# A change to a kernel

A Trainium2 kernel in raw Bass for eight cores. Each change is traced through the code before it is run; then its result is given, and at the end why.

## The inputs

From the reference program:

~~~python
kernel_name = 'mk_adaln_d1_jaxref_2048_d534ad'
def setup_inputs(seed: int = 0):
    np.random.seed(seed)
    _w = jnp.asarray
    def _L0_attn_setup():
        import jax, jax.numpy as jnp
        import numpy as np
        B, S, DIM = (2, 2048, 2048)
        NUM_HEADS, HEAD_DIM, KV_PER = (16, 128, 1)
        NUM_KV = NUM_HEADS * KV_PER
        QKV_OUT = (NUM_HEADS + 2 * NUM_KV) * HEAD_DIM
        key = jax.random.key(seed)
        k1, k2, k3 = jax.random.split(key, 3)
        x = jax.random.normal(k1, (B, S, DIM), dtype=jnp.float32)
        w_qkv = jax.random.normal(k2, (DIM, QKV_OUT), dtype=jnp.float32) * DIM ** (-0.5)
        w_out = jax.random.normal(k3, (NUM_HEADS * HEAD_DIM, DIM), dtype=jnp.float32) * (NUM_HEADS * HEAD_DIM) ** (-0.5)
        return {'x': x, 'w_qkv': w_qkv, 'w_out': w_out}
    _L0_attn_in = _L0_attn_setup()
    def _L0_ffn_setup():
        import jax, jax.numpy as jnp
        import numpy as np
        BLOCK_SIZE = 128
        TOP_K = 16
        key = jax.random.key(seed)
        ks = jax.random.split(key, 6)
        B, S, D = (4, 2048, 2048)
        I, R, NB = (8192, 128, 64)
        s = lambda k, shape, fan_in: jax.random.normal(k, shape, jnp.float32) * (1.0 / np.sqrt(fan_in))
        return {'x': jax.random.normal(ks[0], (B, S, D), jnp.float32), 'gate_w': s(ks[1], (I, D), D), 'up_w': s(ks[2], (I, D), D), 'down_w': s(ks[3], (D, I), I), 'router_w1': s(ks[4], (R, D), D), 'router_w2': s(ks[5], (NB, R), R)}
    _L0_ffn_in = _L0_ffn_setup()
    _L0_c = _w((lambda *s: np.random.randn(*s).astype(np.float32) * 0.05)(8, 2048))
    _L0_wmod = _w((lambda *s: np.random.randn(*s).astype(np.float32) * 0.05)(2048, 6 * 2048) * (2048 ** -0.5))
    _d = {
        "L0_attn_x": _L0_attn_in["x"],
        "L0_attn_w_qkv": _L0_attn_in["w_qkv"],
        "L0_attn_w_out": _L0_attn_in["w_out"],
        "L0_ffn_gate_w": _L0_ffn_in["gate_w"],
        "L0_ffn_up_w": _L0_ffn_in["up_w"],
        "L0_ffn_down_w": _L0_ffn_in["down_w"],
        "L0_ffn_router_w1": _L0_ffn_in["router_w1"],
        "L0_ffn_router_w2": _L0_ffn_in["router_w2"],
        "L0_c": _L0_c,
        "L0_wmod": _L0_wmod,
    }
    _x0 = _d["L0_attn_x"]
    _d["L0_attn_x"] = jax.random.normal(jax.random.fold_in(jax.random.key(seed), 1), (8, 2048, 2048), dtype=_x0.dtype)
    del _x0
    return _d
~~~

## The kernel

This version passes the check below.

~~~python
import numpy as np
import concourse.bass as bass
import concourse.mybir as mybir
from concourse.bass_utils import run_bass_kernel_spmd
F32 = mybir.dt.float32
BF16 = mybir.dt.bfloat16
AF = mybir.ActivationFunctionType
OP = mybir.AluOpType
AX = mybir.AxisListType.X
S, D, NT, NDC, H, I, NB = 2048, 2048, 16, 16, 16, 8192, 64
EXP_BIAS = -12.0
QK_SCALE = 1.0 / 128.0 ** 0.5
NSLOT = H * 32
GRP = 8
NGRP = NB // GRP
class Chain:
    def __init__(self, e, sem):
        self.e, self.sem, self.n = e, sem, 0
    def step(self, ins):
        ins.then_inc(self.sem, 1)
        self.n += 1
    def last(self):
        if self.n:
            self.e.wait_ge(self.sem, self.n)
class Fills:
    def __init__(self):
        self.v, self.q, self.k, self.tr = {}, {}, {}, {}
        self.n = 0
        for s in range(4):
            for t in range(4):
                self.v[0, 4 * s + t] = self.take()
            self.q[0, s] = self.take()
            self.k[0, s] = self.take()
        for s in range(NSLOT):
            if self.has_tr(s):
                self.tr[self.tr_of(s)] = self.take()
            if s % 2 == 0:
                f = self.at(s)
                if f:
                    kind, a, b = f
                    {"v": self.v, "q": self.q, "k": self.k}[kind][a, b] = self.take()
        self.tr[63] = self.take()
    def take(self):
        self.n += 1
        return self.n - 1
    @staticmethod
    def has_tr(s):
        return s % 8 == 2 and s >= 10
    @staticmethod
    def tr_of(s):
        return (s - 10) // 8
    @staticmethod
    def at(s):
        h, r = divmod(s, 32)
        j = r // 2
        if h < 14:
            if j % 2 == 0:
                return "v", h // 2 + 1, (h % 2) * 8 + j // 2
            j //= 2
        elif h == 15 or j >= 8:
            return None
        return ("q" if j < 4 else "k"), h + 1, j % 4
    def w_last(self, w):
        return (self.q if w % 2 == 0 else self.k)[w // 2, 3]
FILL = Fills()
def ffn_round(r):
    first = ((0, 0), (0, 1), (0, 2), (1, 0), (1, 1), (1, 2), (0, 3), (1, 3))
    return first[r] if r < 8 else divmod(r, 4)
BLOCK_END = {}
for _r in range(4 * NB):
    BLOCK_END[ffn_round(_r)[0]] = _r
def build_nc():
    nc = bass.Bass("TRN2", target_bir_lowering=False)
    x_hbm = nc.dram_tensor("x", [S, D], F32, kind="ExternalInput").ap()
    c_h = nc.dram_tensor("c", [1, D], F32, kind="ExternalInput").ap()
    wmod_h = nc.dram_tensor("wmod", [6 * D, D], F32, kind="ExternalInput").ap()
    wqk_h = nc.dram_tensor("wqk", [H * 2 * 128, D], F32, kind="ExternalInput").ap()
    wv_h = nc.dram_tensor("wv", [8 * 128, 2 * D], F32, kind="ExternalInput").ap()
    wout_h = nc.dram_tensor("w_out", [4 * 128, 8192], F32, kind="ExternalInput").ap()
    wgu_h = nc.dram_tensor("wgu", [I, 2 * D], F32, kind="ExternalInput").ap()
    wd_h = nc.dram_tensor("wd", [I, D], F32, kind="ExternalInput").ap()
    r1_h = nc.dram_tensor("r1T", [128, D], F32, kind="ExternalInput").ap()
    r2_h = nc.dram_tensor("r2T", [128, NB], F32, kind="ExternalInput").ap()
    y_hbm = nc.dram_tensor("y", [S, D], F32, kind="ExternalOutput").ap()
    acc_h = nc.dram_tensor("acc", [S, D], F32, kind="Internal").ap()
    vec_h = nc.dram_tensor("vec", [2, D], F32, kind="Internal").ap()
    maskT_h = nc.dram_tensor("maskT", [NB, S], BF16, kind="Internal").ap()
    def alloc(name, shape, dt):
        return nc.alloc_sbuf_tensor(name, shape, dt).ap()
    ident = alloc("ident", [128, 128], BF16)
    identf = alloc("identf", [128, 128], F32)
    r2T = alloc("r2T_sb", [128, NB], F32)
    modv = alloc("modv", [128, 96], F32)
    parts = alloc("parts", [128, 256], F32)
    ca1 = alloc("ca1", [128, 16], F32)
    cb1 = alloc("cb1", [128, 16], F32)
    gcol = alloc("gcol", [128, 32], F32)
    gtmp = alloc("gtmp", [128, 32], F32)
    bnst = alloc("bnst", [128, 24], F32)
    mv = alloc("mv", [128, 32], F32)
    lnt = alloc("lnt", [128, 8], F32)
    rstd = alloc("rstd", [128, 16], F32)
    nmr = alloc("nmr", [128, 16], F32)
    inv4 = alloc("inv4", [128, 8], F32)
    m8 = alloc("m8", [128, 8], F32)
    R1 = alloc("R1", [128, 32768], BF16)
    R2 = alloc("R2", [128, 32768], BF16)
    M = alloc("M", [128, 37952], BF16)
    PS = nc.alloc_psum_tensor("PS", [128, 4096], F32).ap()
    def bank(i):
        return PS[:, 512 * i:512 * (i + 1)]
    def bankb(i):
        return bank(i).bitcast(BF16)
    def mb(byte, n):
        return M[:, byte // 2:byte // 2 + n]
    def mf(byte, n):
        return M[:, byte // 2:byte // 2 + 2 * n].bitcast(F32)
    hT = R1.rearrange("p (c t) -> p c t", c=16)
    combT = R2.rearrange("p (c t) -> p c t", c=16)
    h2T = combT
    x_a = [R2[:, 4096 * j:4096 * (j + 1)].bitcast(F32) for j in range(8)]
    pt = [mb(2048 * j, 1024) for j in range(2)]
    qT = [mb(4096 + 8192 * j, 2048) for j in range(2)]
    kT = [mb(8192 + 8192 * j, 2048) for j in range(2)]
    vv = [mb(20480 + 8256 * j, 4128).rearrange("p (t h j) -> p t h j", t=16, h=2) for j in range(2)]
    cst = [mb(36992 + 1024 * j, 512) for j in range(2)]
    wqk = [mb(39040 + 4096 * j, 2048).rearrange("p (c j) -> p c j", c=16) for j in range(3)]
    wv = [mb(51328 + 8192 * j, 4096).rearrange("p (c j) -> p c j", c=16) for j in range(2)]
    wm = [mb(67712 + 1024 * j, 512) for j in range(4)]
    silu_rep = mb(71808, 2048)
    wm_p = [mb(4096 + 4096 * j, 2048) for j in range(8)]
    c_rep = x_a[7]
    xs = [mf(b, 2048) for b in (51328, 59520, 4096, 20480, 12288)]
    ga_rep = mf(39040, 2048)
    lo = [mb(47232 + 1024 * j, 512) for j in range(4)]
    f32b = [mf(2048 * j, 512) for j in range(2)]
    r1f = xs[4]
    r1hi = mb(67712, 2048).rearrange("p (c j) -> p c j", c=16)
    r1lo = mb(71808, 2048).rearrange("p (c j) -> p c j", c=16)
    rr = mf(32832, 512)
    lg = mf(34880, 256)
    lz = mf(35904, 64)
    lz2 = mf(36160, 64)
    mask_tm = mb(36416, 256)
    mask_fm = mb(36928, 512)[0:64, :]
    wo = [R1[:, 8192 * j:8192 * (j + 1)].rearrange("p (c j) -> p c j", c=16) for j in range(4)]
    gu = [R1[:, 4096 * j:4096 * (j + 1)].rearrange("p (a c j) -> p a c j", a=2, c=16) for j in range(3)]
    hid = R1[:, 16384:32768].rearrange("p (b t) -> p b t", b=GRP)
    mrep = [mb(39040 + 1024 * j, 512) for j in range(8)]
    sil = [mb(28736 + 1024 * j, 512) for j in range(2)]
    um = [mb(30784 + 1024 * j, 512) for j in range(2)]
    wd = [mb(b + 4096 * j, 2048) for b in (4096, 51328) for j in range(4)]
    ys = [mf(20480, 2048), R1[:, 12288:16384].bitcast(F32), mf(67712, 2048)]
    gb_rep = [mf(0, 1024), mf(47232, 1024)]
    def sem(name):
        return nc.alloc_semaphore(name)
    s_gi, s_mk4 = sem("gp_init"), sem("mask_part")
    s_con, s_one, s_c, s_r2 = sem("con"), sem("ones"), sem("c_in"), sem("r2_in")
    s_dv = sem("dve_step")
    s_silu = sem("silu_c")
    s_wmp = [sem(f"wmp_in{j}") for j in range(8)]
    s_wm = [sem(f"wm_in{j}") for j in range(4)]
    s_mod, s_ca1, s_stt = sem("mod"), sem("ca1"), sem("mod_piece")
    s_xa = [sem(f"x_in{j}") for j in range(8)]
    s_var, s_rt, s_ln, s_xh = sem("ln_var"), sem("ln_root"), sem("ln_stat"), sem("xhat")
    s_t, s_ta, s_td = sem("x_tr"), sem("x_ev_act"), sem("x_ev_dve")
    s_wqk = [sem(f"wqk_in{j}") for j in range(3)]
    s_wv = [sem(f"wv_in{j}") for j in range(2)]
    s_u, s_ue = sem("fill_mm"), sem("fill_ev")
    s_s, s_exp, s_pv, s_cst = sem("s_mm"), sem("exp"), sem("pv_mm"), sem("norm")
    s_gc, s_vec, s_ga, s_gb = sem("gate_cols"), sem("vec_out"), sem("ga_in"), sem("gb_in")
    s_cb1 = sem("cb1")
    s_wo = [sem(f"wo_in{j}") for j in range(4)]
    s_r1, s_r1s = sem("r1_in"), sem("r1_split")
    s_op, s_x1 = sem("op_mm"), sem("x1")
    s_xs = [sem(f"xs_in{j}") for j in range(5)]
    s_xo = [sem(f"x1_out{j}") for j in range(5)]
    s_var2, s_rt2, s_ln2, s_xh2 = sem("ln2_var"), sem("ln2_root"), sem("ln2_stat"), sem("xhat2")
    s_t2, s_f, s_hi, s_lo = sem("h2_tr"), sem("h2_f32"), sem("h2_hi"), sem("h2_lo")
    s_z, s_rr, s_lg, s_mk = sem("rz_mm"), sem("rr"), sem("lg_mm"), sem("mask")
    s_mt, s_mf, s_mo = sem("mask_tr"), sem("mask_fm"), sem("mask_out")
    s_mr = [sem(f"mrep_in{j}") for j in range(8)]
    s_gu = [sem(f"gu_in{j}") for j in range(3)]
    s_wd = [sem(f"wd_in{j}") for j in range(8)]
    s_g, s_up, s_si, s_um, s_hid = sem("g_mm"), sem("u_mm"), sem("silu"), sem("um"), sem("hid")
    s_dn, s_y = sem("dn_mm"), sem("y_add")
    s_yi = [sem(f"y_in{j}") for j in range(3)]
    s_yo = [sem(f"y_out{j}") for j in range(3)]
    def pe_fill(e, u, kind, a, b, first, last):
        dst = bank(6 + u % 2)
        if first == 0:
            if u >= 2:
                e.wait_ge(s_ue, u - 1)
            if kind == "v":
                e.wait_ge(s_wv[a % 2], 16 * (a // 2 + 1))
            else:
                w = 2 * a + (kind == "k")
                e.wait_ge(s_wqk[w % 3], 16 * (w // 3 + 1))
        for dc in range(first, last):
            if kind == "v":
                mm = e.matmul(dst[:, 0:256], hT[:, dc, b * 128:(b + 1) * 128], wv[a % 2][:, dc, :],
                              start=(dc == 0), stop=(dc == 15))
            else:
                w = 2 * a + (kind == "k")
                mm = e.matmul(dst, wqk[w % 3][:, dc, :], hT[:, dc, b * 512:(b + 1) * 512],
                              start=(dc == 0), stop=(dc == 15))
        if last == 16:
            mm.then_inc(s_u, 1)
    def pe_head_tr(e, qi):
        u = FILL.tr[qi]
        e.wait_ge(s_ue, u - 1)
        e.wait_ge(s_cst, qi + 1)
        for st in range(4):
            mm = e.matmul(bankb(6 + u % 2)[:, st * 128:(st + 1) * 128],
                          cst[qi % 2][:, st * 128:(st + 1) * 128], ident,
                          start=(st == 0), stop=(st == 3), is_transpose=True)
        mm.then_inc(s_u, 1)
    def pe_x_tr(e, t, strip, dc):
        if t >= 4:
            e.wait_ge(s_ta if t % 2 == 0 else s_td, (t - 4) // 2 + 1)
        for k in range(4):
            i = 4 * strip + k
            if dc == 0:
                e.wait_ge(s_xh, i + 1)
            mm = e.matmul(bank(t % 4)[:, k * 128:(k + 1) * 128], x_a[i % 8][:, dc * 128:(dc + 1) * 128],
                          identf, start=(k == 0), stop=(k == 3), is_transpose=True)
        mm.then_inc(s_t, 1)
    def pe_scores(e, s):
        h, r = divmod(s, 32)
        q, g = divmod(r, 8)
        if s >= 2:
            e.wait_ge(s_exp, s - 1)
        if r == 0:
            e.wait_ge(s_ue, FILL.q[h, 3] + 1)
        if q == 0 and g % 2 == 0:
            e.wait_ge(s_ue, FILL.k[h, g // 2] + 1)
        for k in range(2):
            t = 2 * g + k
            mm = e.matmul(bank(2 * (s % 2) + k), kT[h % 2][:, t * 128:(t + 1) * 128],
                          qT[h % 2][:, q * 512:(q + 1) * 512], start=True, stop=True)
        mm.then_inc(s_s, 1)
    def pe_values(e, s):
        h, r = divmod(s, 32)
        q, g = divmod(r, 8)
        if s % 64 == 0:
            e.wait_ge(s_ue, FILL.v[h // 2, 15] + 1)
        if g == 0 and s:
            e.wait_ge(s_cst, s // 8)
        e.wait_ge(s_exp, s + 1)
        for k in range(2):
            for st in range(4):
                mm = e.matmul(bank(4 + st // 2)[:, (st % 2) * 129:(st % 2) * 129 + 129],
                              pt[s % 2][:, k * 512 + st * 128:k * 512 + (st + 1) * 128],
                              vv[(h // 2) % 2][:, 2 * g + k, h % 2, :],
                              start=(g == 0 and k == 0 and st % 2 == 0), stop=(g == 7 and k == 1),
                              skip_group_check=True)
        mm.then_inc(s_pv, 1)
    def pe_h2_tr(e, s, dc):
        t = 16 * s + dc
        if t >= 2:
            e.wait_ge(s_hi, t - 1)
        else:
            e.wait_ge(s_cst, 64)
        for k in range(4):
            i = 4 * s + k
            if dc == 0:
                e.wait_ge(s_xh2, i + 1)
            mm = e.matmul(bank(4 + t % 2)[:, k * 128:(k + 1) * 128], xs[i % 5][:, dc * 128:(dc + 1) * 128],
                          identf, start=(k == 0), stop=(k == 3), is_transpose=True)
        mm.then_inc(s_t2, 1)
        if dc >= 2:
            pe_router(e, s, dc - 2)
        if dc == 15:
            pe_router(e, s, 14)
            pe_router(e, s, 15)
    def pe_router(e, s, dc):
        t = 16 * s + dc
        if dc == 0:
            if s == 0:
                e.wait_ge(s_r1s, 2)
                e.wait_ge(s_ue, FILL.n)
            else:
                e.wait_ge(s_mf, s)
        e.wait_ge(s_hi, t + 1)
        hi_v = h2T[:, dc, s * 512:(s + 1) * 512]
        e.matmul(bank(6), r1hi[:, dc, :], hi_v, start=(dc == 0), stop=False)
        e.matmul(bank(6), r1lo[:, dc, :], hi_v, start=False, stop=False)
        e.wait_ge(s_lo, t + 1)
        e.matmul(bank(6), r1hi[:, dc, :], lo[t % 4], start=False, stop=(dc == 15)).then_inc(s_z, 1)
    def pe_logits(e, s):
        e.wait_ge(s_rr, s + 1)
        if s == 0:
            e.wait_ge(s_r2, 16)
            e.wait_ge(s_ue, FILL.n)
        else:
            e.wait_ge(s_mk, s)
        for tt in range(4):
            mm = e.matmul(bank(7)[:, tt * 64:(tt + 1) * 64], rr[:, tt * 128:(tt + 1) * 128], r2T,
                          start=True, stop=True, skip_group_check=True)
        mm.then_inc(s_lg, 1)
    def pe_mask_tr(e, s):
        e.wait_ge(s_mk, s + 1)
        for tt in range(4):
            mm = e.matmul(bankb(6)[0:64, tt * 128:(tt + 1) * 128], mask_tm[:, tt * 64:(tt + 1) * 64], ident,
                          start=(tt == 0), stop=(tt == 3), is_transpose=True)
        mm.then_inc(s_mt, 1)
    def pe(e):
        e.wait_ge(s_con, 4)
        t = 0
        for dc in range(NDC):
            for strip in range(2):
                pe_x_tr(e, t, strip, dc)
                t += 1
        u = 0
        for strip in range(4):
            if strip >= 2:
                for dc in range(NDC):
                    pe_x_tr(e, t, strip, dc)
                    t += 1
            done = (32, 32, 48, 64)[strip]
            e.wait_ge(s_ta, done // 2)
            e.wait_ge(s_td, done // 2)
            for k in range(4):
                pe_fill(e, u + k, "v", 0, 4 * strip + k, 0, 16)
            pe_fill(e, u + 4, "q", 0, strip, 0, 16)
            pe_fill(e, u + 5, "k", 0, strip, 0, 16)
            u += 6
        e.wait_ge(s_one, 2)
        pe_scores(e, 0)
        for s in range(NSLOT):
            if s + 1 < NSLOT:
                pe_scores(e, s + 1)
            if FILL.has_tr(s):
                pe_head_tr(e, FILL.tr_of(s))
            f = FILL.at(s - s % 2)
            if f:
                kind, a, b = f
                tile = {"v": FILL.v, "q": FILL.q, "k": FILL.k}[kind][a, b]
                pe_fill(e, tile, kind, a, b, 8 * (s % 2), 8 * (s % 2) + 8)
            pe_values(e, s)
        for i in range(NT):
            for n in range(4):
                k = 4 * i + n
                if k >= 4:
                    e.wait_ge(s_x1, k - 3)
                else:
                    e.wait_ge(s_exp, NSLOT)
                    e.wait_ge(s_wo[n], 16)
                if i % 4 == 0 and n == 0:
                    e.wait_ge(s_ue, FILL.tr[60 + i // 4] + 1)
                for c in range(16):
                    mm = e.matmul(bank(k % 4), combT[:, c, i * 128:(i + 1) * 128], wo[n][:, c, :],
                                  start=(c == 0), stop=(c == 15))
                mm.then_inc(s_op, 1)
                if k == 0:
                    pe_head_tr(e, 63)
                if i >= 4:
                    s = (i - 4) // 4
                    if i % 4 == 0 and n >= 2:
                        for dc in range(8 * n - 16, 8 * n - 8):
                            pe_h2_tr(e, s, dc)
                    if i % 4 == 1 and n == 0:
                        pe_logits(e, s)
                    if i % 4 == 1 and n == 3:
                        pe_mask_tr(e, s)
        for G in range(NGRP):
            for r in range(32 * G, 32 * G + 32):
                b, strip = ffn_round(r)
                if r < 2:
                    e.wait_ge(s_x1, 61 + 2 * r)
                else:
                    e.wait_ge(s_si, r - 1)
                e.wait_ge(s_gu[b % 3], 16 * (b // 3 + 1))
                e.wait_ge(s_hi, 16 * (strip + 1))
                for dc in range(16):
                    mm = e.matmul(bank(2 * (r % 2)), gu[b % 3][:, 0, dc, :],
                                  h2T[:, dc, strip * 512:(strip + 1) * 512],
                                  start=(dc == 0), stop=(dc == 15))
                mm.then_inc(s_g, 1)
                if r < 2:
                    e.wait_ge(s_x1, 62 + 2 * r)
                else:
                    e.wait_ge(s_um, r - 1)
                for dc in range(16):
                    mm = e.matmul(bank(2 * (r % 2) + 1), gu[b % 3][:, 1, dc, :],
                                  h2T[:, dc, strip * 512:(strip + 1) * 512],
                                  start=(dc == 0), stop=(dc == 15))
                mm.then_inc(s_up, 1)
                if 1 <= r <= 4:
                    for dc in range(4 * r - 4, 4 * r):
                        pe_h2_tr(e, 3, dc)
                if r == 5:
                    pe_logits(e, 3)
                if r == 6:
                    pe_mask_tr(e, 3)
            if G == 0:
                e.wait_ge(s_mf, 4)
            for i in range(NT):
                for n in range(4):
                    k = G * 64 + 4 * i + n
                    if k >= 4:
                        e.wait_ge(s_y, k - 3)
                    if i % 4 == 0 and n == 0:
                        e.wait_ge(s_hid, 32 * G + 29 + i // 4)
                    for b in range(GRP):
                        if i == 0 and n == 0:
                            e.wait_ge(s_wd[b], 16 * (G + 1))
                        mm = e.matmul(bank(4 + k % 4), hid[:, b, i * 128:(i + 1) * 128],
                                      wd[b][:, n * 512:(n + 1) * 512], start=(b == 0), stop=(b == GRP - 1))
                    mm.then_inc(s_dn, 1)
    def act_root(e, i, var, root):
        e.wait_ge(var, i + 1)
        e.activation(lnt[:, 1:2], lnt[:, 0:1], AF.Sqrt).then_inc(root, 1)
    def act_xhat(e, i):
        act_root(e, i, s_var, s_rt)
        e.wait_ge(s_ln, i + 1)
        e.activation(x_a[i % 8], x_a[i % 8], AF.Identity, scale=rstd[:, i:i + 1], bias=nmr[:, i:i + 1]
                     ).then_inc(s_xh, 1)
    def act_x_ev(e, t, strip, dc):
        e.wait_ge(s_t, t + 1)
        e.wait_ge(s_ca1, dc + 1)
        e.activation(hT[:, dc, strip * 512:(strip + 1) * 512], bank(t % 4), AF.Identity,
                     scale=ca1[:, dc:dc + 1], bias=modv[:, dc:dc + 1]).then_inc(s_ta, 1)
    def act_xhat2(e, i):
        e.wait_ge(s_ln2, i + 1)
        e.wait_ge(s_xo[i % 5], 16 * (i // 5 + 1))
        e.activation(xs[i % 5], xs[i % 5], AF.Identity, scale=rstd[:, i:i + 1], bias=nmr[:, i:i + 1]
                     ).then_inc(s_xh2, 1)
    def act_hi(e, s, dc):
        t = 16 * s + dc
        e.wait_ge(s_t2, t + 1)
        if t >= 2:
            e.wait_ge(s_lo, t - 1)
        else:
            e.wait_ge(s_cb1, 1)
        e.activation(f32b[t % 2], bank(4 + t % 2), AF.Identity, scale=cb1[:, dc:dc + 1],
                     bias=modv[:, 48 + dc:49 + dc]).then_inc(s_f, 1)
        e.activation(h2T[:, dc, s * 512:(s + 1) * 512], bank(4 + t % 2), AF.Identity,
                     scale=cb1[:, dc:dc + 1], bias=modv[:, 48 + dc:49 + dc]).then_inc(s_hi, 1)
    def act_rr(e, s):
        e.wait_ge(s_z, 16 * (s + 1))
        if s:
            e.wait_ge(s_lg, s)
        e.activation(rr, bank(6), AF.Silu).then_inc(s_rr, 1)
    def act(e):
        e.wait_ge(s_c, 16)
        e.activation(silu_rep, c_rep, AF.Silu).then_inc(s_silu, 1)
        for i in range(8):
            act_xhat(e, i)
        for dc in range(NDC):
            act_x_ev(e, 2 * dc, 0, dc)
        for i in range(8, 12):
            act_xhat(e, i)
        for dc in range(0, 8, 2):
            act_x_ev(e, 32 + dc, 2, dc)
        act_xhat(e, 12)
        for dc in range(8, 16, 2):
            act_x_ev(e, 32 + dc, 2, dc)
        for i in range(13, 16):
            act_xhat(e, i)
        for dc in range(0, 16, 2):
            act_x_ev(e, 48 + dc, 3, dc)
        for s in range(NSLOT):
            e.wait_ge(s_s, s + 1)
            if s >= 2:
                e.wait_ge(s_pv, s - 1)
            else:
                e.wait_ge(s_con, 5)
            e.activation(pt[s % 2], PS[:, 1024 * (s % 2):1024 * (s % 2) + 1024], AF.Exp,
                         bias=gtmp[:, 31:32], scale=QK_SCALE).then_inc(s_exp, 1)
        for i in range(NT):
            if i >= 4 and i % 4 == 0:
                for dc in range(16):
                    act_hi(e, i // 4 - 1, dc)
            act_root(e, i, s_var2, s_rt2)
            if i >= 4 and i % 4 == 0:
                act_rr(e, i // 4 - 1)
            act_xhat2(e, i)
        for r in range(4 * NB):
            if 2 <= r <= 5:
                for dc in range(4 * r - 8, 4 * r - 4):
                    act_hi(e, 3, dc)
            if r == 5:
                act_rr(e, 3)
            e.wait_ge(s_g, r + 1)
            if r >= 2:
                e.wait_ge(s_hid, r - 1)
            e.activation(sil[r % 2], bank(2 * (r % 2)), AF.Silu).then_inc(s_si, 1)
    def dve_var(e, c, i, done):
        c.last()
        c.step(e.bn_aggr(mv[:, 2 * i:2 * i + 2], bnst))
        c.last()
        e.tensor_scalar(lnt[:, 0:1], mv[:, 2 * i + 1:2 * i + 2], 1e-5, None, OP.add).then_inc(done, 1)
    def dve_rstd(e, c, i, var, root, done):
        ve, sd, r0, a, b = (lnt[:, j:j + 1] for j in range(5))
        e.wait_ge(root, i + 1)
        c.step(e.reciprocal(r0, sd))
        c.last()
        e.wait_ge(var, i + 1)
        c.step(e.scalar_tensor_tensor(a, r0, r0, ve, OP.mult, OP.mult))
        c.last()
        c.step(e.tensor_scalar(b, a, -0.5, 1.5, OP.mult, OP.add))
        c.last()
        c.step(e.tensor_mul(rstd[:, i:i + 1], r0, b))
        c.last()
        e.scalar_tensor_tensor(nmr[:, i:i + 1], mv[:, 2 * i:2 * i + 1], -1.0, rstd[:, i:i + 1],
                               OP.mult, OP.mult).then_inc(done, 1)
    def dve_stat(e, c, i):
        xt = x_a[i % 8]
        e.wait_ge(s_xa[i % 8], 16 * (i // 8 + 1))
        if i:
            e.wait_ge(s_ln, i)
        for q in range(4):
            c.step(e.bn_stats(bnst[:, 6 * q:6 * q + 6], xt[:, 512 * q:512 * (q + 1)]))
        dve_var(e, c, i, s_var)
    def dve_x_ev(e, t, strip, dc):
        e.wait_ge(s_t, t + 1)
        e.wait_ge(s_ca1, dc + 1)
        e.tensor_scalar(hT[:, dc, strip * 512:(strip + 1) * 512], bank(t % 4), ca1[:, dc:dc + 1],
                        modv[:, dc:dc + 1], OP.mult, OP.add).then_inc(s_td, 1)
    def dve_fill_ev(e, u, kind, a, b):
        e.wait_ge(s_u, u + 1)
        src = bank(6 + u % 2)
        if kind == "v":
            e.tensor_copy(vv[a % 2][:, b, :, 0:128], src[:, 0:256].rearrange("p (a c) -> p a c", a=2)
                          ).then_inc(s_ue, 1)
        else:
            dst = (qT if kind == "q" else kT)[a % 2]
            e.tensor_copy(dst[:, b * 512:(b + 1) * 512], src).then_inc(s_ue, 1)
    def dve_head_ev(e, qi):
        u = FILL.tr[qi]
        h, q = divmod(qi, 4)
        e.wait_ge(s_u, u + 1)
        e.tensor_copy(combT[:, h, q * 512:(q + 1) * 512], bankb(6 + u % 2)[:, 0:512]).then_inc(s_ue, 1)
    def dve_norm(e, c, qi):
        acc = PS[:, 2048:3072].rearrange("p (b r) -> p b r", b=2)[:, :, 0:258] \
            .rearrange("p b (a j) -> p b a j", a=2)
        iv = inv4[:, 4 * (qi % 2):4 * (qi % 2) + 4].rearrange("p (b a j) -> p b a j", b=2, a=2)
        e.wait_ge(s_pv, 8 * qi + 8)
        if qi >= 2:
            e.wait_ge(s_u, FILL.tr[qi - 2] + 1)
        c.step(e.reciprocal(iv, acc[:, :, :, 128:129]))
        c.last()
        e.tensor_tensor(cst[qi % 2].rearrange("p (b a j) -> p b a j", b=2, a=2), acc[:, :, :, 0:128],
                        iv.to_broadcast([128, 2, 2, 128]), OP.mult).then_inc(s_cst, 1)
    def dve_gates(e, c, g):
        src = modv[:, 32 + 48 * g:48 + 48 * g]
        ta, tb = gtmp[:, 0:16], gcol[:, 16 * g:16 * g + 16]
        c.last()
        c.step(e.tensor_scalar(ta, src, 0.0, 2.0, OP.is_ge, OP.mult))
        c.step(e.scalar_tensor_tensor(tb, src, -1.0, src, OP.mult, OP.max))
        c.last()
        c.step(e.tensor_scalar(ta, ta, -1.0, None, OP.add))
        c.last()
        e.scalar_tensor_tensor(tb, tb, 0.25, ta, OP.max, OP.mult).then_inc(s_gc, 1)
    def dve_x1(e, c, i, n):
        k = 4 * i + n
        if n == 0:
            e.wait_ge(s_xs[i % 5], 16 * (i // 5 + 1))
            if i == 0:
                e.wait_ge(s_ga, 16)
            else:
                e.wait_ge(s_ln2, i)
        e.wait_ge(s_op, k + 1)
        c.step(e.tensor_mul(bank(k % 4), bank(k % 4), ga_rep[:, n * 512:(n + 1) * 512]))
        c.last()
        xn = xs[i % 5][:, n * 512:(n + 1) * 512]
        e.tensor_add(xn, bank(k % 4), xn).then_inc(s_x1, 1)
        e.wait_ge(s_x1, k + 1)
        c.step(e.bn_stats(bnst[:, 6 * n:6 * n + 6], xn))
    def dve_ln2(e, c, i):
        dve_var(e, c, i, s_var2)
        dve_rstd(e, c, i, s_var2, s_rt2, s_ln2)
    def dve_lo(e, s, dc):
        t = 16 * s + dc
        e.wait_ge(s_f, t + 1)
        e.wait_ge(s_hi, t + 1)
        if t >= 4:
            e.wait_ge(s_z, t - 3)
        e.tensor_sub(lo[t % 4], f32b[t % 2], h2T[:, dc, s * 512:(s + 1) * 512]).then_inc(s_lo, 1)
    def dve_top(e, c, s):
        e.wait_ge(s_lg, s + 1)
        if s:
            e.wait_ge(s_mt, s)
        c.step(e.tensor_copy(lg, bank(7)[:, 0:256]))
        for tt in range(4):
            lgt = lg[:, tt * 64:(tt + 1) * 64]
            if tt:
                e.wait_ge(s_mk4, 3 * s + tt)
            elif s:
                e.wait_ge(s_mk, s)
            c.last()
            c.step(e.max(out=m8, in_=lgt))
            c.last()
            c.step(e.match_replace(out=lz, in_to_replace=m8, in_values=lgt, imm_value=-1e30))
            c.last()
            c.step(e.max(out=m8, in_=lz))
            c.last()
            c.step(e.match_replace(out=lz2, in_to_replace=m8, in_values=lz, imm_value=-1e30))
            c.last()
            e.tensor_tensor(mask_tm[:, tt * 64:(tt + 1) * 64], lgt, lz2, OP.not_equal
                            ).then_inc(s_mk4 if tt < 3 else s_mk, 1)
    def dve_mask_fm(e, s):
        e.wait_ge(s_mt, s + 1)
        if s:
            e.wait_ge(s_mo, 16 * s)
        e.tensor_copy(mask_fm, bankb(6)[0:64, 0:512]).then_inc(s_mf, 1)
    def dve_round(e, r):
        e.wait_ge(s_up, r + 1)
        e.wait_ge(s_mr[r % 8], 16 * (r // 8 + 1))
        b, strip = ffn_round(r)
        if r >= 2:
            e.wait_ge(s_hid, r - 1)
        e.tensor_mul(um[r % 2], bank(2 * (r % 2) + 1), mrep[r % 8]).then_inc(s_um, 1)
        e.wait_ge(s_um, r + 1)
        e.wait_ge(s_si, r + 1)
        if r // 32 and r % 32 == 0:
            e.wait_ge(s_dn, 64 * (r // 32))
        e.tensor_mul(hid[:, b % GRP, strip * 512:(strip + 1) * 512], um[r % 2], sil[r % 2]
                     ).then_inc(s_hid, 1)
    def dve(e):
        c = Chain(e, s_dv)
        e.memset(gtmp[:, 31:32], EXP_BIAS).then_inc(s_con, 1)
        e.wait_ge(s_silu, 1)
        t = 0
        for m in range(32):
            dc, half = divmod(m, 2)
            if m % 3 == 0 and m // 3 < 8:
                dve_stat(e, c, m // 3)
            if m % 3 == 1 and m // 3 < 8:
                dve_rstd(e, c, m // 3, s_var, s_rt, s_ln)
            e.wait_ge(s_wmp[m % 8], 16 * (m // 8 + 1))
            e.scalar_tensor_tensor(wm_p[m % 8], wm_p[m % 8], 1.0, silu_rep, OP.mult, OP.mult,
                                   accum_out=modv[:, 16 * half + dc:16 * half + dc + 1]).then_inc(s_mod, 1)
            if half == 1:
                e.wait_ge(s_mod, m + 1)
                e.tensor_scalar(ca1[:, dc:dc + 1], modv[:, 16 + dc:17 + dc], 1.0, None, OP.add
                                ).then_inc(s_ca1, 1)
                if dc >= 11:
                    dve_x_ev(e, 2 * (dc - 11) + 1, 1, dc - 11)
        for dc in range(5, NDC):
            dve_x_ev(e, 2 * dc + 1, 1, dc)
        e.memset(vv[0][:, :, :, 128:129], 1.0).then_inc(s_one, 1)
        e.memset(vv[1][:, :, :, 128:129], 1.0).then_inc(s_one, 1)
        e.wait_ge(s_one, 2)
        u = 0
        for strip in range(4):
            if strip >= 2:
                for dc in range(1, 16, 2):
                    dve_x_ev(e, 16 * strip + dc, strip, dc)
                    if strip == 2 and dc in (5, 13):
                        dve_stat(e, c, 12 + dc // 8)
                    if strip == 2 and dc in (7, 15):
                        dve_rstd(e, c, 12 + dc // 8, s_var, s_rt, s_ln)
            for k in range(4):
                dve_fill_ev(e, u + k, "v", 0, 4 * strip + k)
                if k == 0 and strip < 3:
                    dve_stat(e, c, (8, 10, 14)[strip])
                if k == 1 and strip < 3:
                    dve_rstd(e, c, (8, 10, 14)[strip], s_var, s_rt, s_ln)
                if k == 3 and strip < 3:
                    dve_stat(e, c, (9, 11, 15)[strip])
            dve_fill_ev(e, u + 4, "q", 0, strip)
            if strip < 3:
                dve_rstd(e, c, (9, 11, 15)[strip], s_var, s_rt, s_ln)
            dve_fill_ev(e, u + 5, "k", 0, strip)
            u += 6
        for s in range(NSLOT):
            if s % 2 == 0:
                m = s // 2
                j, q = divmod(m, 4)
                e.wait_ge(s_wm[m % 4], 16 * (m // 4 + 1))
                e.scalar_tensor_tensor(wm[m % 4], wm[m % 4], 1.0, silu_rep[:, q * 512:(q + 1) * 512],
                                       OP.mult, OP.mult, accum_out=parts[:, m:m + 1]).then_inc(s_stt, 1)
            if FILL.has_tr(s):
                dve_head_ev(e, FILL.tr_of(s))
            if s % 2 == 1:
                f = FILL.at(s - 1)
                if f:
                    kind, a, b = f
                    tile = {"v": FILL.v, "q": FILL.q, "k": FILL.k}[kind][a, b]
                    dve_fill_ev(e, tile, kind, a, b)
            if s % 8 == 7:
                dve_norm(e, c, s // 8)
            if s == 128:
                e.wait_ge(s_stt, 64)
                c.step(e.reduce_sum(modv[:, 32:48], parts[:, 0:64].rearrange("p (t k) -> p t k", k=4), axis=AX))
                dve_gates(e, c, 0)
        e.wait_ge(s_stt, 256)
        c.step(e.reduce_sum(modv[:, 48:96], parts[:, 64:256].rearrange("p (t k) -> p t k", k=4), axis=AX))
        dve_gates(e, c, 1)
        e.tensor_scalar(cb1, modv[:, 64:80], 1.0, None, OP.add).then_inc(s_cb1, 1)
        c.last()
        dve_head_ev(e, 63)
        e.wait_ge(s_r1, 16)
        e.tensor_copy(r1hi.rearrange("p c j -> p (c j)"), r1f).then_inc(s_r1s, 1)
        e.wait_ge(s_r1s, 1)
        e.tensor_sub(r1lo.rearrange("p c j -> p (c j)"), r1f, r1hi.rearrange("p c j -> p (c j)")
                     ).then_inc(s_r1s, 1)
        for i in range(NT):
            s = i // 4 - 1
            for n in range(4):
                dve_x1(e, c, i, n)
                if i >= 4 and i % 4 == 0 and n >= 2:
                    for dc in range(8 * n - 16, 8 * n - 8):
                        dve_lo(e, s, dc)
            dve_ln2(e, c, i)
            if i >= 4 and i % 4 == 0:
                dve_top(e, c, s)
            if i >= 5 and i % 4 == 1:
                dve_mask_fm(e, i // 4 - 1)
        for G in range(NGRP):
            for r in range(32 * G, 32 * G + 32):
                if r == 6:
                    dve_top(e, c, 3)
                    dve_mask_fm(e, 3)
                dve_round(e, r)
                if 1 <= r <= 4:
                    for dc in range(4 * r - 4, 4 * r):
                        dve_lo(e, 3, dc)
            if G == 0:
                e.wait_ge(s_gb, 32)
            for i in range(NT):
                k0 = G * 16 + i
                yt = ys[k0 % 3]
                e.wait_ge(s_yi[k0 % 3], 16 * (k0 // 3 + 1))
                for n in range(4):
                    k = 4 * k0 + n
                    bk = bank(4 + k % 4)
                    e.wait_ge(s_dn, k + 1)
                    c.step(e.tensor_mul(bk, bk, gb_rep[n // 2][:, (n % 2) * 512:(n % 2) * 512 + 512]))
                    c.last()
                    yn = yt[:, n * 512:(n + 1) * 512]
                    e.tensor_add(yn, bk, yn).then_inc(s_y, 1)
    def sp_x2(e, i):
        if i >= 5:
            e.wait_ge(s_t2, 16 * ((i - 5) // 4 + 1))
        e.dma_start(xs[i % 5], x_hbm[i * 128:(i + 1) * 128, :]).then_inc(s_xs[i % 5], 16)
    def sp_mask(e, r):
        b, strip = ffn_round(r)
        if r >= 8:
            e.wait_ge(s_hid, r - 7)
        e.dma_start(mrep[r % 8], maskT_h[b:b + 1, strip * 512:(strip + 1) * 512].broadcast_to([128, 512])
                    ).then_inc(s_mr[r % 8], 16)
    def sp_y_load(e, k):
        i = k % 16
        if k >= 3:
            e.wait_ge(s_yo[k % 3], 16 * (k // 3))
        if k >= 16:
            e.wait_ge(s_yo[(k - 16) % 3], 16 * ((k - 16) // 3 + 1))
        e.dma_start(ys[k % 3], acc_h[i * 128:(i + 1) * 128, :]).then_inc(s_yi[k % 3], 16)
    def sp_mask_out(e, s):
        e.wait_ge(s_mf, s + 1)
        e.dma_start(maskT_h[:, s * 512:(s + 1) * 512], mask_fm).then_inc(s_mo, 16)
    def sp(e):
        e.dma_start(c_rep, c_h.broadcast_to([128, D])).then_inc(s_c, 16)
        e.dma_start(r2T, r2_h).then_inc(s_r2, 16)
        for i in range(16):
            if i == 7:
                e.wait_ge(s_silu, 1)
            if i >= 8:
                e.wait_ge(s_t, 31 if i < 12 else 32)
            e.dma_start(x_a[i % 8], x_hbm[i * 128:(i + 1) * 128, :]).then_inc(s_xa[i % 8], 16)
        e.wait_ge(s_gc, 1)
        e.dma_start(vec_h[0:1, :].rearrange("a (k p) -> (a p) k", p=128), gcol[:, 0:16],
                    allow_slow_non_contiguous=True).then_inc(s_vec, 16)
        e.wait_ge(s_u, FILL.v[7, 15] + 1)
        sp_x2(e, 0)
        sp_x2(e, 1)
        e.wait_ge(s_u, FILL.k[15, 3] + 1)
        e.wait_ge(s_vec, 16)
        e.dma_start(ga_rep, vec_h[0:1, :].broadcast_to([128, D])).then_inc(s_ga, 16)
        e.wait_ge(s_pv, 448)
        sp_x2(e, 3)
        e.wait_ge(s_s, 480)
        sp_x2(e, 2)
        e.wait_ge(s_s, 512)
        e.dma_start(r1f, r1_h).then_inc(s_r1, 16)
        e.wait_ge(s_gc, 2)
        e.dma_start(vec_h[1:2, :].rearrange("a (k p) -> (a p) k", p=128), gcol[:, 16:32],
                    allow_slow_non_contiguous=True).then_inc(s_vec, 16)
        e.wait_ge(s_r1s, 2)
        sp_x2(e, 4)
        for i in range(NT):
            e.wait_ge(s_x1, 4 * (i + 1))
            e.dma_start(acc_h[i * 128:(i + 1) * 128, :], xs[i % 5]).then_inc(s_xo[i % 5], 16)
            if i >= 4 and i % 4 == 0:
                for j in range(i + 1, min(i + 5, NT)):
                    sp_x2(e, j)
            if i >= 5 and i % 4 == 1:
                sp_mask_out(e, i // 4 - 1)
        e.wait_ge(s_mo, 48)
        for r in range(6):
            sp_mask(e, r)
        e.wait_ge(s_vec, 32)
        e.wait_ge(s_z, 64)
        e.wait_ge(s_lo, 64)
        e.wait_ge(s_hi, 64)
        for hf in range(2):
            e.dma_start(gb_rep[hf], vec_h[1:2, hf * 1024:(hf + 1) * 1024].broadcast_to([128, 1024])
                        ).then_inc(s_gb, 16)
        sp_mask_out(e, 3)
        e.wait_ge(s_mo, 64)
        for j in range(5):
            e.wait_ge(s_xo[j], 16 * ((NT - 1 - j) // 5 + 1))
        e.wait_ge(s_t2, 64)
        e.wait_ge(s_op, 64)
        for r in range(6, 12):
            sp_mask(e, r)
        for G in range(NGRP):
            for r in range(max(12, 32 * G), 32 * G + 32):
                sp_mask(e, r)
            for i in range(NT):
                k = G * 16 + i
                if G == 0 and i == 0:
                    sp_y_load(e, 0)
                    sp_y_load(e, 1)
                e.wait_ge(s_y, 4 * (k + 1))
                dst = acc_h if G < NGRP - 1 else y_hbm
                e.dma_start(dst[i * 128:(i + 1) * 128, :], ys[k % 3]).then_inc(s_yo[k % 3], 16)
                if k + 2 < 16 * NGRP:
                    sp_y_load(e, k + 2)
        for j in range(3):
            e.wait_ge(s_yo[j], 16 * len([k for k in range(16 * NGRP) if k % 3 == j]))
    def gp_wqk(e, w):
        if w >= 3:
            e.wait_ge(s_u, FILL.w_last(w - 3) + 1)
        e.dma_start(wqk[w % 3].rearrange("p c j -> p (c j)"), wqk_h[w * 128:(w + 1) * 128, :]
                    ).then_inc(s_wqk[w % 3], 16)
    def gp_wv(e, p):
        if p >= 2:
            e.wait_ge(s_u, FILL.v[p - 2, 15] + 1)
        e.dma_start(wv[p % 2].rearrange("p c j -> p (c j)"), wv_h[p * 128:(p + 1) * 128, :]
                    ).then_inc(s_wv[p % 2], 16)
    def gp_wm(e, m):
        if m >= 4:
            e.wait_ge(s_stt, m - 3)
        j, q = divmod(m, 4)
        n = 32 + j
        e.dma_start(wm[m % 4], wmod_h[n * 128:(n + 1) * 128, q * 512:(q + 1) * 512]).then_inc(s_wm[m % 4], 16)
    def gp_gu(e, b):
        if b >= 3:
            e.wait_ge(s_up, BLOCK_END[b - 3] + 1)
        e.dma_start(gu[b % 3].rearrange("p a c j -> p (a c j)"), wgu_h[b * 128:(b + 1) * 128, :]
                    ).then_inc(s_gu[b % 3], 16)
    def gp(e):
        e.memset(ident, 0.0).then_inc(s_gi, 1)
        e.memset(identf, 0.0).then_inc(s_gi, 1)
        e.wait_ge(s_gi, 2)
        e.affine_select(out=ident, in_=ident, compare_op=OP.not_equal, fill=1.0, base=0,
                        pattern=[[-1, 128]], channel_multiplier=1).then_inc(s_con, 2)
        e.affine_select(out=identf, in_=identf, compare_op=OP.not_equal, fill=1.0, base=0,
                        pattern=[[-1, 128]], channel_multiplier=1).then_inc(s_con, 2)
        for m in range(32):
            if m >= 8:
                e.wait_ge(s_mod, m - 7)
            dc, half = divmod(m, 2)
            n = 16 * half + dc
            e.dma_start(wm_p[m % 8], wmod_h[n * 128:(n + 1) * 128, :]).then_inc(s_wmp[m % 8], 16)
            if m == 27:
                gp_wv(e, 0)
        gp_wqk(e, 0)
        gp_wqk(e, 1)
        gp_wqk(e, 2)
        gp_wv(e, 1)
        for m in range(4):
            gp_wm(e, m)
        for s in range(0, NSLOT, 2):
            if s % 16 == 0 and s // 16 + 3 < 32:
                gp_wqk(e, s // 16 + 3)
            if s % 64 == 0 and s // 64 + 2 < 8:
                gp_wv(e, s // 64 + 2)
            if s % 4 == 0 and 14 * 32 + 16 <= s < 14 * 32 + 32:
                if s == 14 * 32 + 16:
                    e.wait_ge(s_u, FILL.k[15, 3] + 1)
                n = (s - 14 * 32 - 16) // 4
                e.dma_start(wo[n].rearrange("p c j -> p (c j)"), wout_h[n * 128:(n + 1) * 128, :]
                            ).then_inc(s_wo[n], 16)
            if s // 2 + 4 < 256:
                gp_wm(e, s // 2 + 4)
        e.wait_ge(s_op, 61)
        gp_gu(e, 0)
        e.wait_ge(s_op, 62)
        gp_gu(e, 1)
        gp_gu(e, 2)
        for b in range(NB):
            G, j = divmod(b, GRP)
            if j == 0:
                if G:
                    e.wait_ge(s_dn, 64 * G)
                else:
                    e.wait_ge(s_t2, 64)
            e.dma_start(wd[j], wd_h[b * 128:(b + 1) * 128, :]).then_inc(s_wd[j], 16)
            if b + 3 < NB:
                gp_gu(e, b + 3)
    with nc.Block() as block:
        @block.tensor
        def _(e):
            pe(e)
        @block.scalar
        def _(e):
            act(e)
        @block.vector
        def _(e):
            dve(e)
        @block.sync
        def _(e):
            sp(e)
        @block.gpsimd
        def _(e):
            gp(e)
    return nc
_CACHE = {}
def _get_nc():
    if "nc" not in _CACHE:
        _CACHE["nc"] = build_nc()
    return _CACHE["nc"]
def kernel(**inputs):
    nc = _get_nc()
    def arr(name):
        return np.asarray(inputs[name], dtype=np.float32)
    x = np.ascontiguousarray(arr("L0_attn_x"))
    c_all = np.ascontiguousarray(arr("L0_c"))
    w = arr("L0_attn_w_qkv").reshape(16, 128, 3, 16, 128)
    wqk = w[:, :, 0:2].transpose(3, 2, 1, 0, 4)
    wv = w[:, :, 2].reshape(16, 128, 8, 256).transpose(2, 1, 0, 3)
    wo = arr("L0_attn_w_out").reshape(16, 128, 4, 512).transpose(2, 1, 0, 3)
    g = arr("L0_ffn_gate_w").reshape(64, 128, 16, 128).transpose(0, 3, 2, 1)
    u = arr("L0_ffn_up_w").reshape(64, 128, 16, 128).transpose(0, 3, 2, 1)
    shared = {
        "wmod": np.ascontiguousarray(arr("L0_wmod").T),
        "wqk": np.ascontiguousarray(wqk).reshape(16 * 2 * 128, 2048),
        "wv": np.ascontiguousarray(wv).reshape(1024, 4096),
        "w_out": np.ascontiguousarray(wo).reshape(512, 8192),
        "wgu": np.ascontiguousarray(np.stack([g, u], axis=2)).reshape(8192, 4096),
        "wd": np.ascontiguousarray(arr("L0_ffn_down_w").T),
        "r1T": np.ascontiguousarray(arr("L0_ffn_router_w1").reshape(128, 16, 128).transpose(2, 1, 0)
                                    ).reshape(128, 2048),
        "r2T": np.ascontiguousarray(arr("L0_ffn_router_w2").T),
    }
    per_core = []
    for core in range(8):
        m = dict(shared)
        m["x"] = np.ascontiguousarray(x[core])
        m["c"] = np.ascontiguousarray(c_all[core:core + 1])
        per_core.append(m)
    res = run_bass_kernel_spmd(nc, per_core, core_ids=list(range(8)))
    return np.stack([res.results[i]["y"] for i in range(8)], axis=0)
~~~

## The check

Each version is built for the chip and then run in the instruction-level simulator with its race detector on. The run must end, and the outputs must be finite and agree with the reference within bounds. A version can fail by a data race, a semaphore race, a deadlock, NaN or inf, wrong values, a read of memory that it has not written, or a refusal by the build. The simulator fills memory that was never written with NaN and refuses most reads of bytes that still belong to an earlier tile.

## Change 1, to the kernel above

~~~diff
--- before.py
+++ after.py
@@ -216,15 +216,44 @@
                           start=(st == 0), stop=(st == 3), is_transpose=True)
         mm.then_inc(s_u, 1)
     def pe_x_tr(e, t, strip, dc):
-        if t >= 4:
-            e.wait_ge(s_ta if t % 2 == 0 else s_td, (t - 4) // 2 + 1)
+        if t >= 32:
+            bk = t % 4
+            if t >= 36:
+                if t % 2 == 0:
+                    e.wait_ge(s_ta, 32 + (t - 36) // 2 + 1)
+                else:
+                    e.wait_ge(s_td, (t - 36) // 2 + 1)
+            elif t >= 34:
+                e.wait_ge(s_ue, 4)
+            else:
+                e.wait_ge(s_ta, 32)
+        else:
+            bk = t % 2
+            if t >= 2:
+                e.wait_ge(s_ta, t - 1)
         for k in range(4):
             i = 4 * strip + k
             if dc == 0:
                 e.wait_ge(s_xh, i + 1)
-            mm = e.matmul(bank(t % 4)[:, k * 128:(k + 1) * 128], x_a[i % 8][:, dc * 128:(dc + 1) * 128],
+            mm = e.matmul(bank(bk)[:, k * 128:(k + 1) * 128], x_a[i % 8][:, dc * 128:(dc + 1) * 128],
                           identf, start=(k == 0), stop=(k == 3), is_transpose=True)
         mm.then_inc(s_t, 1)
+    def pe_first_fills(e, dc):
+        if dc == 0:
+            e.wait_ge(s_wv[0], 16)
+            e.wait_ge(s_wqk[0], 16)
+            e.wait_ge(s_wqk[1], 16)
+        e.wait_ge(s_ta, 2 * dc + 1)
+        for k in range(4):
+            mm = e.matmul(bank(2 + k // 2)[:, (k % 2) * 256:(k % 2) * 256 + 256],
+                          hT[:, dc, k * 128:(k + 1) * 128], wv[0][:, dc, :],
+                          start=(dc == 0 and k % 2 == 0), stop=(dc == 15), skip_group_check=True)
+            if dc == 15:
+                mm.then_inc(s_u, 1)
+        for k in range(2):
+            mm = e.matmul(bank(4 + k), wqk[k][:, dc, :], hT[:, dc, 0:512], start=(dc == 0), stop=(dc == 15))
+            if dc == 15:
+                mm.then_inc(s_u, 1)
     def pe_scores(e, s):
         h, r = divmod(s, 32)
         q, g = divmod(r, 8)
@@ -311,20 +340,23 @@
             for strip in range(2):
                 pe_x_tr(e, t, strip, dc)
                 t += 1
-        u = 0
-        for strip in range(4):
+            if dc:
+                pe_first_fills(e, dc - 1)
+        pe_first_fills(e, 15)
+        u = 6
+        for strip in range(1, 4):
             if strip >= 2:
                 for dc in range(NDC):
                     pe_x_tr(e, t, strip, dc)
                     t += 1
-            done = (32, 32, 48, 64)[strip]
-            e.wait_ge(s_ta, done // 2)
-            e.wait_ge(s_td, done // 2)
+                e.wait_ge(s_td, 8 * (strip - 1))
+            e.wait_ge(s_ta, (0, 32, 40, 48)[strip])
             for k in range(4):
                 pe_fill(e, u + k, "v", 0, 4 * strip + k, 0, 16)
             pe_fill(e, u + 4, "q", 0, strip, 0, 16)
             pe_fill(e, u + 5, "k", 0, strip, 0, 16)
             u += 6
+        e.wait_ge(s_ue, 24)
         e.wait_ge(s_one, 2)
         pe_scores(e, 0)
         for s in range(NSLOT):
@@ -419,8 +451,21 @@
     def act_x_ev(e, t, strip, dc):
         e.wait_ge(s_t, t + 1)
         e.wait_ge(s_ca1, dc + 1)
-        e.activation(hT[:, dc, strip * 512:(strip + 1) * 512], bank(t % 4), AF.Identity,
+        e.activation(hT[:, dc, strip * 512:(strip + 1) * 512], bank(t % 4 if t >= 32 else t % 2), AF.Identity,
                      scale=ca1[:, dc:dc + 1], bias=modv[:, dc:dc + 1]).then_inc(s_ta, 1)
+    def act_fill_ev(e, strip, j):
+        u = 6 * strip + j
+        e.wait_ge(s_u, u + 1 if strip else (2, 2, 4, 4, 5, 6)[j])
+        if strip:
+            src = bank(6 + u % 2)
+        else:
+            src = bank((2, 2, 3, 3, 4, 5)[j])[:, 256 * (j % 2) if j < 4 else 0:]
+        if j < 4:
+            e.activation(vv[0][:, 4 * strip + j, :, 0:128], src[:, 0:256].rearrange("p (a c) -> p a c", a=2),
+                         AF.Copy).then_inc(s_ue, 1)
+        else:
+            dst = (qT if j == 4 else kT)[0]
+            e.activation(dst[:, strip * 512:(strip + 1) * 512], src, AF.Copy).then_inc(s_ue, 1)
     def act_xhat2(e, i):
         e.wait_ge(s_ln2, i + 1)
         e.wait_ge(s_xo[i % 5], 16 * (i // 5 + 1))
@@ -447,19 +492,31 @@
         e.activation(silu_rep, c_rep, AF.Silu).then_inc(s_silu, 1)
         for i in range(8):
             act_xhat(e, i)
-        for dc in range(NDC):
-            act_x_ev(e, 2 * dc, 0, dc)
-        for i in range(8, 12):
-            act_xhat(e, i)
+        for t in range(32):
+            act_x_ev(e, t, t % 2, t // 2)
+        for j in range(6):
+            act_fill_ev(e, 0, j)
+        for j in range(4):
+            act_fill_ev(e, 1, j)
+        act_xhat(e, 8)
+        act_fill_ev(e, 1, 4)
+        act_xhat(e, 9)
+        act_fill_ev(e, 1, 5)
+        act_xhat(e, 10)
+        act_xhat(e, 11)
         for dc in range(0, 8, 2):
             act_x_ev(e, 32 + dc, 2, dc)
         act_xhat(e, 12)
         for dc in range(8, 16, 2):
             act_x_ev(e, 32 + dc, 2, dc)
-        for i in range(13, 16):
-            act_xhat(e, i)
+        for j in range(6):
+            act_fill_ev(e, 2, j)
+            if 1 <= j <= 3:
+                act_xhat(e, 12 + j)
         for dc in range(0, 16, 2):
             act_x_ev(e, 48 + dc, 3, dc)
+        for j in range(6):
+            act_fill_ev(e, 3, j)
         for s in range(NSLOT):
             e.wait_ge(s_s, s + 1)
             if s >= 2:
@@ -636,35 +693,22 @@
                 e.wait_ge(s_mod, m + 1)
                 e.tensor_scalar(ca1[:, dc:dc + 1], modv[:, 16 + dc:17 + dc], 1.0, None, OP.add
                                 ).then_inc(s_ca1, 1)
-                if dc >= 11:
-                    dve_x_ev(e, 2 * (dc - 11) + 1, 1, dc - 11)
-        for dc in range(5, NDC):
-            dve_x_ev(e, 2 * dc + 1, 1, dc)
         e.memset(vv[0][:, :, :, 128:129], 1.0).then_inc(s_one, 1)
         e.memset(vv[1][:, :, :, 128:129], 1.0).then_inc(s_one, 1)
         e.wait_ge(s_one, 2)
-        u = 0
-        for strip in range(4):
-            if strip >= 2:
-                for dc in range(1, 16, 2):
-                    dve_x_ev(e, 16 * strip + dc, strip, dc)
-                    if strip == 2 and dc in (5, 13):
-                        dve_stat(e, c, 12 + dc // 8)
-                    if strip == 2 and dc in (7, 15):
-                        dve_rstd(e, c, 12 + dc // 8, s_var, s_rt, s_ln)
-            for k in range(4):
-                dve_fill_ev(e, u + k, "v", 0, 4 * strip + k)
-                if k == 0 and strip < 3:
-                    dve_stat(e, c, (8, 10, 14)[strip])
-                if k == 1 and strip < 3:
-                    dve_rstd(e, c, (8, 10, 14)[strip], s_var, s_rt, s_ln)
-                if k == 3 and strip < 3:
-                    dve_stat(e, c, (9, 11, 15)[strip])
-            dve_fill_ev(e, u + 4, "q", 0, strip)
-            if strip < 3:
-                dve_rstd(e, c, (9, 11, 15)[strip], s_var, s_rt, s_ln)
-            dve_fill_ev(e, u + 5, "k", 0, strip)
-            u += 6
+        for i in range(8, 12):
+            dve_stat(e, c, i)
+            dve_rstd(e, c, i, s_var, s_rt, s_ln)
+        for dc in range(1, 16, 2):
+            dve_x_ev(e, 32 + dc, 2, dc)
+            if dc == 7:
+                dve_stat(e, c, 12)
+                dve_rstd(e, c, 12, s_var, s_rt, s_ln)
+        for i in range(13, 16):
+            dve_stat(e, c, i)
+            dve_rstd(e, c, i, s_var, s_rt, s_ln)
+        for dc in range(1, 16, 2):
+            dve_x_ev(e, 48 + dc, 3, dc)
         for s in range(NSLOT):
             if s % 2 == 0:
                 m = s // 2
@@ -857,10 +901,10 @@
             dc, half = divmod(m, 2)
             n = 16 * half + dc
             e.dma_start(wm_p[m % 8], wmod_h[n * 128:(n + 1) * 128, :]).then_inc(s_wmp[m % 8], 16)
-            if m == 27:
+            if m == 11:
                 gp_wv(e, 0)
-        gp_wqk(e, 0)
-        gp_wqk(e, 1)
+                gp_wqk(e, 0)
+                gp_wqk(e, 1)
         gp_wqk(e, 2)
         gp_wv(e, 1)
         for m in range(4):
~~~

### Trace

1. The hunks, in order.
 - `pe_x_tr`: t < 32 now uses banks 0/1 (`bk = t % 2`), t >= 32 keeps `t % 4`; new waits on s_ta, s_td, s_ue.
 - `pe_first_fills`: new; strip 0's six tiles accumulate in banks 2-5, interleaved by dc; increments s_u six times.
 - `pe`: calls it, starts pe_fill at u = 6 and strip 1, changes the s_ta/s_td thresholds, adds `e.wait_ge(s_ue, 24)`.
 - `act_x_ev`: new bank choice. `act_fill_ev`: new; writes vv[0], qT[0], kT[0], increments s_ue.
 - `act`: takes all 32 early x evictions and the 24 first fill evictions.
 - `dve`: loses those; stats 8-15 reordered.
 - `gp`: wv 0, wqk 0 and wqk 1 load at m == 11.

2. Early transposes. t = 0, 1 write banks 0, 1. At t = 2, `e.wait_ge(s_ta, t - 1)` needs 1, which is ACT's eviction of t = 0 from bank 0. At t = 17 it needs 16, so t = 15 is evicted from bank 1. At t = 31 it needs 30, so t = 29 is out. ACT evicts in the order t = 0..31 and is the only incrementer, so the count names the tile. `bank(t % 4 if t >= 32 else t % 2)` matches. Closed.

3. Does `pe_first_fills` read hT too early? It waits for s_ta >= 2*dc+1: dc = 0 needs 1 (t = 0), dc = 7 needs 15 (t = 14), dc = 15 needs 31 (t = 30). Those are the strip 0 tiles, and only `hT[:, dc, 0:512]` is read. Weights are covered by the three waits of 16 at dc 0; w = 0 is head 0's q and w = 1 its k, matching `wqk[k]` into banks 4 and 5.

4. Does the accumulation hold with two V tiles per bank? In bank 2, k = 0 starts at dc 0 and k = 1 does not. The Trainium skill's PSUM page states that first_mm clears the bits of the whole bank on the written quadrants, and a later matmul without it overwrites where the bit is clear. So k = 1's columns 256:512 are overwritten at dc 0 and added to afterwards. No second start follows in the bank, so no partial sum is lost. Both carry `skip_group_check=True`. Banks 4 and 5 hold one group each. The transposes in between use banks 0/1.

5. Reads of those banks. ACT waits s_u >= (2,2,4,4,5,6)[j]. Increments come at dc 15: V tiles give 1..4, q gives 5, k gives 6. Tile 0 therefore waits for both tiles of bank 2, so no TensorE write meets the ACT read in that bank. Sources: banks 2,2,3,3,4,5 with offsets 0,256,0,256,0,0; the slice `256 * (j % 2) if j < 4 else 0:` parses as a start. The j < 4 output is [128,2,128] and so is its input; ScalarE may read PSUM and write bf16 to SBUF. Legal.

6. Do ACT's writes hit the modulation weights still in use? wm_p covers bytes 4096-36864 of M; qT[0] is at 4096, kT[0] at 8192, vv[0] at 20480-28736. Formerly DVE wrote there behind its own wm_p work. Now ACT must be ordered: its t = 30 and 31 evictions wait `s_ca1, dc + 1` = 16, and DVE issues the 16th ca1 only after `e.wait_ge(s_mod, m + 1)` = 32. All 32 products, each with its DMA already waited for, are complete. The order holds.

7. The ones columns: DVE's memset of `vv[0][:, :, :, 128:129]` can run while ACT writes `[..., 0:128]`. In a 129-element row of 258 bytes these are bytes 256-257 and 0-255, so they are disjoint. PE waits s_one 2 before pe_scores(0), hence before any value matmul. memset of vv[1] over wm_p[6..7] follows the s_mod 32 wait.

8. pe_fill for strip 1: u = 6 waits s_ue 5, u = 7 waits 6, both in fresh banks 6/7. u = 8 waits 7, so tile 6 has left bank 6. u = 11 waits 10, so tile 9 has left bank 7. ACT evicts tiles in order 0..23. `s_ta` 32 covers strip 1 of hT without DVE. Last, u = 23 waits 22, tile 21. Closed.

9. Late transposes. t = 32, 33 wait s_ta 32, which empties banks 0 and 1. t = 34, 35 use banks 2, 3 and wait s_ue 4: V tiles 0-3 evicted. t = 36 waits s_ta 33 (t = 32); t = 37 waits s_td 1 (t = 33, DVE's first now). t = 48 waits 39, and the even evictions 32..44 number 7, so 39 is right. t = 63 waits s_td 14, which is t = 59. Fill thresholds: s_td 8 with s_ta 40, then 16 with 48.

10. Deadlock, following the three queues. ACT reaches xhat(8) after tile 9, needing u = 9, which needs s_ue 8: available. xhat(8) needs DVE's stat 8, which needs the load gated by s_t 31, already reached. DVE's rstd(8) waits ACT's root, which xhat(8) issues first. PE at u = 11 needs only s_ue 10. t = 32 needs s_xh 12, given by xhat 8-11.
 In strip 2 DVE does t = 33,35,37,39, then stat 12; ACT does t = 32..38, then xhat(12). PE can reach t = 39 on s_ta 34 and s_td 2. At t = 44 it needs s_ta 37 (t = 40), after xhat(12), which needs s_var 13 after t = 39. No cycle.
 stat 13 follows DVE's t = 47; ACT's xhat(13) follows tile 13, whose fill needs s_ue 12 and s_td 8. Tiles 14 and 15 alternate with xhat 14 and 15. t = 48 needs s_xh 16, after fills 12-17. Tail fills 18-23 need s_ue 17-22. All progress.
 Early phase: PE at first_fills(0) waits for loads issued at m == 11, which need s_mod 4; DVE's m loop no longer waits for PE at all.

11. x_a reuse and statistics. Loads 8-11 wait s_t 31, after t = 30, the last reader of x_a[0..3]; 12-15 wait 32, after t = 31. Each dve_stat waits s_ln >= i and is followed by its rstd, so bnst and lnt are not overwritten early.

12. s_ue now has two incrementers: ACT for 24, then DVE. DVE's first needs s_u 25, from PE work after `e.wait_ge(s_ue, 24)`. Counts never mix, and ACT's vv[0] writes precede DVE's later ones. That wait also frees banks 4 and 5 before pe_values, and banks 0-3 were freed by s_ta 48 and s_td 16.

13. Moved loads: wv[0] at 51328-59520 and wqk[0..1] at 39040-47232 lie outside wm_p, silu_rep (71808) and cst (ends 39040). Nobody uses those bytes earlier.

14. Forecast: no fault was found. The riskiest new access is ACT's write of qT[0], kT[0] and vv[0] over wm_p; s_ca1 16 behind s_mod 32 closes it. What remains is a detector coarser than bytes on the ones columns of step 7. The version is expected to pass.

Verdict before the run: it passes the check (chance of passing: 88 in 100).

### Result

The version passed the check. It also gave the right result on a Trainium2 chip.

## Why change 1 passed

A near version failed with a data race:

~~~text
PsumBankConflict: PSUM bank conflict (core 0): Activation READ(PS) and the earlier PE WRITE(PS) both use PSUM bank 2, partitions 0-31, and nothing orders them: the earlier instruction is PE instruction #220 and engine Activation is only synchronized with PE instructions through #219.
Prior Instruction I-323 :  PE Matmult out=[dt.float32@PS_set+1280:[[4096, 128], [1, 256]]] in=[dt.bfloat16@M_set+29504:[[37952, 128], [1, 256]], dt.bfloat16@R1_set+30848:[[32768, 128], [1, 128]]] start_tensor_calc=False stop_tensor_calc=True tile_size=(128, 128) tile_position=(0, 0)  update:S[fill_mm]++1
[cut]
~~~

From that version to this one:

~~~diff
--- before.py
+++ after.py
@@ -456,5 +456,5 @@
     def act_fill_ev(e, strip, j):
         u = 6 * strip + j
-        e.wait_ge(s_u, u + 1)
+        e.wait_ge(s_u, u + 1 if strip else (2, 2, 4, 4, 5, 6)[j])
         if strip:
             src = bank(6 + u % 2)
~~~

The weakest place is PSUM banks 2 and 3, where `pe_first_fills` puts two V tiles in one bank: `bank(2 + k // 2)[:, (k % 2) * 256:(k % 2) * 256 + 256]`. Each tile raises s_u by its own matmul at dc 15, so s_u = 1 says only that columns 0:256 of bank 2 are finished. The k = 1 matmul into columns 256:512 comes next on PE.

The near version waited `u + 1`. For j = 0 that is 1, and ACT could read bank 2 while that next matmul wrote it. The message shows this: ACT is synchronized through PE instruction #219, and the conflicting one is #220, a Matmult at PS_set+1280 (bank 2 starts at 1024, plus 256) with `stop_tensor_calc=True`. The columns are disjoint, but the Trainium skill's PSUM page makes the conflict unit bank and quadrant, reads against writes included.

This version waits `(2, 2, 4, 4, 5, 6)[j]`, so both tiles of a bank are finished before either is read; j = 2 would have had the same fault in bank 3 at s_u = 3. Banks 4 and 5 hold one group each, and later strips put one tile in a bank of 6 or 7, so `u + 1` suffices there. The single start per shared bank keeps the sums intact.

The trace in hindsight. The forecast was right. Step 5 decided it: "Tile 0 therefore waits for both tiles of bank 2", which is exactly the line the near version lacked. Step 4's account of the shared bank's start flag also stands.

Recounted: the early-phase load wait (s_mod 4 at m == 11), s_ta 37 at t = 44 (t = 40 evicted), s_ta 39 at t = 48 (t = 44 evicted), s_td 14 at t = 63 (t = 59 evicted), all correct. 

The doubt left open in step 14, a detector coarser than bytes on the ones columns, is settled for the simulator by the pass. Step 14 named ACT's writes over wm_p as the riskiest access; they are ordered, but the near version broke at the shared banks instead.

To carry over. When two accumulation tiles are packed into the same quadrants of one PSUM bank and drained by another engine, check that each drain waits for the last matmul into that bank, not only for its own tile's last matmul, or that PE waits for the drain before its next matmul into that bank.
